# A change to a kernel

A Trainium2 kernel in Tile. Each change is traced through the code before it is run; then its result is given, and at the end why.

## The inputs

From the reference program:

~~~python
kernel_name = 'mk_seq_postln_d4_jaxref_r4_6b13e6'
~~~

The reference program's inputs, by name, type and shape:

~~~text
L0_attn_x: float32 [2, 1024, 1024]
L0_attn_Wqk_w: float32 [256, 1024]
L0_attn_Wqk_b: float32 [256]
L0_attn_Wv_w: float32 [128, 1024]
L0_attn_Wv_b: float32 [128]
L0_attn_Wo_w: float32 [1024, 128]
L0_attn_Wo_b: float32 [1024]
L0_ffn_up: float32 [16, 64, 256]
L0_ffn_down: float32 [16, 256, 64]
L0_ffn_perm: int32 [1024]
L1_attn_conv_w: float32 [3, 1024, 768]
L1_attn_conv_b: float32 [768]
L1_attn_wq: float32 [256, 16, 64]
L1_attn_bq: float32 [16, 64]
L1_attn_wk: float32 [256, 16, 64]
L1_attn_bk: float32 [16, 64]
L1_attn_wv: float32 [256, 16, 64]
L1_attn_bv: float32 [16, 64]
L1_attn_wo: float32 [16, 64, 256]
L1_attn_bo: float32 [256]
L1_attn_proj_w: float32 [256, 1024]
L1_attn_proj_b: float32 [1024]
L1_ffn_weight: float32 [1024, 1024]
L1_ffn_bias: float32 [1024]
L1_ffn_gate_w: float32 [8, 1024]
L1_ffn_in_channel_scale: float32 [8, 1024]
L1_ffn_out_channel_scale: float32 [8, 1024]
L2_attn_in_proj_w: float32 [1024, 4096]
L2_attn_conv_w: float32 [2048, 4]
L2_attn_conv_b: float32 [2048]
L2_attn_x_proj_w: float32 [96, 2048]
L2_attn_dt_proj_w: float32 [2048, 64]
L2_attn_dt_bias: float32 [2048]
L2_attn_A_log: float32 [2048, 16]
L2_attn_D_param: float32 [2048]
L2_attn_out_proj_w: float32 [1024, 2048]
L2_attn_dt_ln_w: float32 [64]
L2_attn_B_ln_w: float32 [16]
L2_attn_C_ln_w: float32 [16]
L2_ffn_w_packed: int32 [1024, 512]
L2_ffn_w_scales: float32 [1024, 8]
L2_ffn_perm: int32 [1024]
L2_ffn_bias: float32 [1024]
L3_attn_Wqkv: float32 [1024, 768]
L3_attn_bqkv: float32 [768]
L3_attn_Wo: float32 [256, 1024]
L3_attn_bo: float32 [1024]
L3_ffn_base_W: float32 [1024, 1024]
L3_ffn_base_b: float32 [1024]
L3_ffn_router_W: float32 [15, 1024]
L3_ffn_router_b: float32 [15]
L3_ffn_A: float32 [8, 16, 1024]
L3_ffn_B: float32 [8, 1024, 16]
L3_ffn_expert_map: int32 [15]
~~~

## The kernel

This version passes the check below. Parts that the changes do not touch are left out, as marked.

~~~python
import math
from contextlib import ExitStack
import concourse.bass as bass
import concourse.tile as tile
from concourse import mybir
from concourse.masks import make_identity
F = mybir.dt.float32
I = mybir.dt.int32
R = mybir.dt.float32r
AF = mybir.ActivationFunctionType
ALU = mybir.AluOpType
AX = mybir.AxisListType
PSUM = bass.MemoryType.PSUM
DRAM = bass.MemoryType.DRAM
P = 128
B = 2
S = 1024
D = 1024
NT = S // P
KD = D // P
HALF = 512
WB = 8
class Net:
    def __init__(self, ctx, tc, ins, out):
        self.tc, self.nc, self.i, self.out = tc, tc.nc, ins, out
        nc = self.nc
        self.const = ctx.enter_context(tc.tile_pool(name="const", bufs=1))
        self.wp = ctx.enter_context(tc.tile_pool(name="wp", bufs=WB))
        self.bp = ctx.enter_context(tc.tile_pool(name="bp", bufs=2))
        self.sp = ctx.enter_context(tc.tile_pool(name="sp", bufs=3))
        self.pp = ctx.enter_context(tc.tile_pool(name="pp", bufs=8, space=PSUM))
        self.dp = ctx.enter_context(tc.tile_pool(name="dp", bufs=1, space=DRAM))
# ... lines 33 to 35 left out
        self.x = c.tile([P, NT, D], F, name="x")
# ... lines 37 to 39 left out
        self.ident = c.tile([P, P], F, name="ident")
        make_identity(nc, self.ident)
# ... lines 42 to 48 left out
    def nm(self, s):
        self.count += 1
        return f"{s}_{self.count}"
    def ps(self):
        return self.pp.tile([P, HALF], F, tag="ps", name=self.nm("ps"))
    def small(self, shape, tag, dtype=F):
        return self.sp.tile(shape, dtype, tag=tag, name=self.nm(tag))
    def w(self, src=None, rows=P):
        t = self.wp.tile([P, 1024], F, tag="w", name=self.nm("w"))
        if src is not None:
            n = src.shape[-1]
            self.nc.sync.dma_start(t[:rows, :n], src)
        return t
    def param(self, pool, name, shape, dtype=F):
        t = pool.tile(shape, dtype, name=self.nm(name))
        self.nc.sync.dma_start(t, self.i[name])
        return t
    def row(self, name):
        t = self.bp.tile([P, D], F, tag="row", name=self.nm("row"))
        self.nc.sync.dma_start(t, self.i[name].partition_broadcast(P))
        return t
    def evac(self, out, in_):
        self.evacs += 1
        if self.evacs % 2:
            self.nc.vector.tensor_copy(out, in_)
        else:
            self.nc.scalar.copy(out, in_)
    def mm(self, out, pairs):
        n = len(pairs)
        for j, (lhsT, rhs) in enumerate(pairs):
            self.nc.tensor.matmul(out, lhsT, rhs, start=j == 0, stop=j == n - 1)
    def xcols(self, k, t0, n):
        return self.xT[:, k, 1 + t0 : 1 + t0 + n]
    def load_x(self, b):
        for tt in range(NT):
            self.nc.sync.dma_start(self.x[:, tt, :], self.i["x"][b, tt * P : (tt + 1) * P, :])
            self.to_xT(tt)
    def to_xT(self, tt):
        nc = self.nc
        for g in range(2):
            p = self.ps()
            for j in range(4):
                k = 4 * g + j
                nc.tensor.transpose(p[:, j * P : (j + 1) * P], self.x[:, tt, k * P : (k + 1) * P], self.ident)
            self.evac(
                self.xT[:, 4 * g : 4 * g + 4, 1 + tt * P : 1 + (tt + 1) * P],
                p.rearrange("p (k t) -> p k t", k=4),
# ... lines 96 to 101 stand in the diff
    def ln(self, tt):
        self.ln_stats(tt)
        self.ln_roots([tt])
        self.ln_scale(tt)
    def ln_stats(self, tt):
        nc = self.nc
        st = self.small([P, 2, 6], "st")
        for h in range(2):
            nc.vector.bn_stats(st[:, h, :], self.x[:, tt, h * HALF : (h + 1) * HALF])
        nc.vector.bn_aggr(self.mv[:, tt, :], st.rearrange("p a b -> p (a b)"))
    def ln_roots(self, tts):
        nc = self.nc
        v, y = [t[:, tts[0] : tts[-1] + 1, 1] for t in (self.mv, self.rs)]
        nc.vector.tensor_scalar(v, v, 1e-5, None, ALU.add)
        self.rsqrt(y, v)
    def rsqrt(self, y, v):
        nc = self.nc
        self.table()
        nc.scalar.activation(y, v, AF.Ln)
        nc.scalar.activation(y, y, AF.Exp, scale=-0.5)
        t = self.small(list(y.shape), "rsq")
        nc.vector.tensor_tensor(t, y, y, ALU.mult)
        nc.vector.tensor_tensor(t, t, v, ALU.mult)
        nc.vector.tensor_scalar(t, t, -0.5, 1.5, ALU.mult, ALU.add)
        nc.vector.tensor_tensor(y, y, t, ALU.mult)
    def ln_scale(self, tt):
        self.nc.vector.tensor_scalar(
            self.x[:, tt, :], self.x[:, tt, :], self.mv[:, tt, 0:1], self.rs[:, tt, 1:2], ALU.subtract, ALU.mult
        )
    def table(self):
        if self.other:
            self.nc.scalar.preload_act_table_set("natural_log_exp_and_others")
        self.other = False
    def softmax_rows(self, t, shape, tag):
        nc = self.nc
        p, a, n = shape
        m = self.small([p, a], tag + "m")
        nc.vector.tensor_reduce(m, t, AX.X, ALU.max)
        nc.vector.tensor_tensor(t, t, m.unsqueeze(2).to_broadcast(shape), ALU.subtract)
        nc.scalar.activation(t, t, AF.Exp)
        s = self.small([p, a], tag + "s")
        nc.vector.tensor_reduce(s, t, AX.X, ALU.add)
# ... lines 144 to 146 left out
    def l0(self, b):
# ... lines 148 to 150 left out
        row = self.row("l0_bo")
        for tt in range(NT):
# ... lines 153 to 155 left out
        xd, yd = [[self.dp.tile([D, HALF], F, name=self.nm(n)) for _ in range(2)] for n in ("xd", "yd")]
        with self.tc.tile_pool(name=self.nm("l0a"), bufs=1) as lp, self.tc.tile_pool(name=self.nm("l0b"), bufs=2) as tp:
            bias = self.param(lp, "l0_bqkv", [P, 3])
            idx = self.param(lp, "l0_perm", [P, KD], I)
            def piece(name):
                return lp.tile([P, HALF], F, tag="t", bufs=24, name=self.nm(name))
            def quad(name):
                return lp.tile([P, 4, HALF], F, tag="quad", bufs=3, name=self.nm(name))
# ... lines 164 to 176 left out
            for th in range(2):
                for s, dst in ((0, qT), (1, kT), (2, v)):
# ... lines 179 to 190 left out
                    for q in range(4):
                        nc.tensor.transpose(p[:, q * P : (q + 1) * P], st[:, q * P : (q + 1) * P], self.ident)
# ... lines 193 to 195 left out
            def maxima(th):
# ... lines 197 to 206 left out
                for n, (g, qt, kh) in enumerate(steps):
# ... lines 208 to 218 left out
                    if qt == 3 and kh:
                        p = self.ps()
                        for q in range(4):
                            nc.tensor.transpose(p[:, q * P : (q + 1) * P], nmax[g][:, q], self.ident)
                        nc.vector.tensor_tensor(qT[g][th], qT[g][th], p, ALU.add)
            def attend(th, extra):
# ... lines 225 to 235 left out
                def exps(n):
                    pts[n] = quad("pt")
                    for j, p in enumerate(pss.pop(n)):
# ... lines 239 to 249 left out
                def done(g):
# ... lines 251 to 253 left out
                    for q in range(4):
                        nc.tensor.transpose(p[:, q * P : (q + 1) * P], oT[:, q * P : (q + 1) * P], self.ident)
# ... lines 256 to 258 left out
                    on = tp.tile([P, 16, 16], F, tag="on", name=self.nm("on"))
# ... lines 260 to 282 left out
            def project(tt):
                p = self.ps()
                nc.tensor.transpose(p[:, :P], ao[:, tt, :], self.ident)
                aoT = tp.tile([P, P], F, tag="aoT", name=self.nm("aoT"))
                nc.vector.tensor_copy(aoT, p[:, :P])
                for nh in range(2):
                    p = self.ps()
                    nc.tensor.matmul(p, aoT, wo[:, nh * HALF : (nh + 1) * HALF], start=True, stop=True)
                    self.add_x(tt, nh, p)
                self.ln_stats(tt)
# ... lines 293 to 304 left out
            def blocks(th, extra):
# ... lines 306 to 310 left out
                        pss = [self.ps() for _ in range(2)]
                        for hh in range(2):
                            r = slice(64 * hh, 64 * hh + 64)
                            nc.tensor.matmul(pss[hh], up[j // 4][r, c : c + P], ts[th][j][r, :], start=True, stop=True)
                        gls[j].append(pss)
                def gelus(j):
                    gl = quad("g")
                    self.other = True
                    for m in range(2):
                        for hh in range(2):
                            nc.scalar.activation(gl[:, 2 * m + hh, :], gls[j][m][hh], AF.Gelu)
                    gls[j] = gl
                def downs(j):
                    gl = gls.pop(j)
                    po = self.ps()
                    for m in range(2):
                        for hh in range(2):
                            h = 2 * j + hh
                            nc.tensor.matmul(
                                po[64 * hh : 64 * hh + 64, :],
                                down[h // 8][:, ((h % 8) * 2 + m) * 64 : ((h % 8) * 2 + m + 1) * 64],
                                gl[:, 2 * m + hh, :],
                                start=m == 0,
                                stop=m == 1,
                            )
                    o = tp.tile([P, HALF], F, tag="o", bufs=3, name=self.nm("o"))
                    nc.vector.tensor_copy(o, po)
                    nc.gpsimd.indirect_dma_start(
                        out=yd[th][:], out_offset=bass.IndirectOffsetOnAxis(ap=idx[:, j : j + 1], axis=0), in_=o,
                        in_offset=None,
                    )
                ups(0)
                gelus(0)
                for j in range(KD):
                    if j + 1 < KD:
                        ups(j + 1)
                        gelus(j + 1)
                    downs(j)
                    for f in extra.get(j, []):
                        f()
            def back(th):
                ys = [piece("y") for _ in range(KD)]
# ... lines 353 to 367 stand in the diff
                for tt, m in zip(t4, n[:4]):
                    e.setdefault(m, []).append(lambda tt=tt: first(tt))
                e.setdefault(n[4], []).append(lambda: self.ln_roots(t4))
                for tt, m in zip(t4, n[5:]):
                    e.setdefault(m, []).append(lambda tt=tt: (self.ln_scale(tt), self.to_xT(tt)))
                return e
            def at(extra, n, f):
                extra.setdefault(n, []).append(f)
            got = {}
            with self.tc.manual_schedule():
                self.table()
                maxima(0)
                attend(0, {})
                maxima(1)
                e = line(0, project, (0, 1, 3, 4, 5, 6, 7, 8, 9))
                at(e, 9, lambda: store(0))
                at(e, 9, lambda: gather(0))
                attend(1, e)
                project(4)
                project(5)
                e = line(1, project, (-1, -1, 0, 0, 1, 1, 2, 2, 3))
                del e[-1]
                at(e, 3, lambda: store(1))
                for n in (5, 6):
                    at(e, n, lambda: gather(1, 2))
# ... lines 393 to 414 stand in the diff
            cb = self.param(lp, "l1_convb", [P, 6])
            bq = self.param(lp, "l1_bq", [P, 8])
            bk = self.param(lp, "l1_bk", [P, 8])
            bo = self.param(lp, "l1_bo", [P, 2])
            mask = lp.tile([P, P], F, name=self.nm("mask"))
            nc.gpsimd.memset(mask, 0.0)
            nc.gpsimd.affine_select(
                out=mask, in_=mask, compare_op=ALU.is_ge, fill=-1e9, base=0, pattern=[[-1, P]], channel_multiplier=1
            )
            mask4 = lp.tile([P, 4, P], R, name=self.nm("mask4"))
            nc.gpsimd.tensor_copy(mask4, mask.unsqueeze(1).to_broadcast([P, 4, P]))
            identr = lp.tile([P, P], R, name=self.nm("identr"))
# ... lines 427 to 432 stand in the diff
            cb2 = lp.tile([P, 6], F, name=self.nm("cb2"))
            nc.vector.tensor_scalar(cb2, cb, 2.0, None, ALU.mult)
            if b == 0:
                self.cvd = self.dp.tile([6, 2, P, D], F, name=self.nm("cvd"))
            def sums(eng, th, ks, outs):
                v = [
                    self.xT[:, ks, th * HALF + o : th * HALF + o + HALF].rearrange("p k (i s) -> p k i s", s=2)
                    for o in (0, 2)
                ]
                d = [v[j // 2][:, :, :, j % 2] for j in range(4)]
                for j, o in outs:
                    x, y, op = ((2, 1, ALU.add), (2, 1, ALU.subtract), (0, 2, ALU.subtract), (3, 1, ALU.subtract))[j]
                    eng.tensor_tensor(o, d[x], d[y], op)
            def moving(th, j, k):
                cs = slice(256 * (j % 2), 256 * (j % 2) + 256)
                if th == 0:
                    return (qh, kh)[j // 2][:, k, cs]
                if j // 2:
                    return self.xT[:, k, 1 + cs.start : 1 + cs.stop]
                if k == 0:
                    return u0[:, cs]
                return self.xT[:, k - 1, 1 + HALF + cs.start : 1 + HALF + cs.stop]
            def conv(th, co):
                w = {}
                def load():
                    g = [self.w(i["l1_conv"][co, 0])]
                    if b == 0 and th == 0:
                        g1, g2, t = self.w(i["l1_conv"][co, 1]), self.w(i["l1_conv"][co, 2]), self.w()
                        nc.vector.tensor_tensor(t, g[0], g2, ALU.add)
                        nc.vector.tensor_tensor(t, t, g1, ALU.add)
                        nc.vector.scalar_tensor_tensor(g1, g1, -2.0, t, ALU.mult, ALU.add)
                        for n, f in enumerate((t, g1)):
                            nc.sync.dma_start(self.cvd[co, n], f)
                        w["w"] = [t, g1, g[0], g2]
                    else:
                        es = [self.w(self.cvd[co, n]) for n in range(2)]
                        w["w"] = es + g + [self.w(i["l1_conv"][co, 2])]
                def call(j, k):
                    if k == 0 and j % 2 == 0:
                        w["p", j // 2] = self.ps()
                    nc.tensor.matmul(
                        w["p", j // 2][:, 256 * (j % 2) : 256 * (j % 2) + 256], w["w"][j][:, k * P : (k + 1) * P],
                        moving(th, j, k), start=k == 0, stop=k == KD - 1,
                    )
                    if (j, k) == (2, 1):
# ... lines 478 to 484 stand in the diff
                    nc.vector.scalar_tensor_tensor(
                        qkv[:, co, th * HALF : (th + 1) * HALF].rearrange("p (i s) -> p s i", s=2),
                        w["f"].rearrange("p (s i) -> p s i", s=2), 0.5,
# ... lines 488 to 511 stand in the diff
                    for m in range(8):
                        p = self.ps()
                        self.mm(p, [(wt[k][:, m * P : (m + 1) * P], qkv[:, c0 + k, ts]) for k in range(2)])
                        if sc is None:
                            nc.scalar.activation(dst[:, m, :], p, AF.Identity, bias=bias[:, m : m + 1])
                        else:
                            nc.vector.tensor_scalar(dst[:, m, :], p, bias[:, m : m + 1], sc, ALU.add, ALU.mult)
                for tt in range(4):
                    for nh in range(2):
                        ns = slice(nh * HALF, (nh + 1) * HALF)
                        p = self.ps()
                        t0 = th * HALF + tt * P
                        self.mm(p, [(qkv[:, 4 + k, t0 : t0 + P], ws[4 + k][:, ns]) for k in range(2)])
                        nc.vector.tensor_tensor(vh[:, tt, ns], p, bv[:, ns], ALU.add)
            def attend(calls, per):
                units = [(tt, g) for tt in range(4) for g in range(2)]
                sc, st, pts = {}, {}, {}
                calls = list(calls)
                def other(n):
                    for f in calls[:n]:
                        f()
                    del calls[:n]
                def scores(n):
                    tt, g = units[n]
                    tk = slice(tt * P, (tt + 1) * P)
                    sc[n] = [self.ps() for _ in range(2)]
                    for par in range(2):
                        nc.tensor.matmul(
                            sc[n][par], identr, mask4.rearrange("p j k -> p (j k)"), start=True, stop=False
                        )
                    for j in range(4):
                        for par in range(2):
                            r = slice(64 * par, 64 * par + 64)
                            nc.tensor.matmul(
                                sc[n][par][:, j * P : (j + 1) * P], qh[r, 4 * g + j, tk], kh[r, 4 * g + j, tk],
                                start=False, stop=j == 3,
                            )
                def exps(n):
                    nms = []
                    for par in range(2):
                        nm = self.small([P, 4], "l1m")
                        nc.vector.tensor_reduce(
# ... lines 554 to 557 left out
                    for par in range(2):
                        s = spool.tile([P, 4, P], F, tag="s", bufs=4, name=self.nm("s"))
# ... lines 560 to 572 left out
                def turn(n):
                    pts[n] = []
                    for s, _ in st.pop(n):
                        p = self.ps()
                        for j in range(4):
                            nc.tensor.transpose(p[:, j * P : (j + 1) * P], s[:, j, :], self.ident)
                        pt = spool.tile([P, HALF], F, tag="pt", bufs=4, name=self.nm("pt"))
                        nc.vector.tensor_copy(pt, p)
                        pts[n].append(pt)
                def outputs(n):
                    tt, g = units[n]
                    po = self.ps()
                    for j in range(4):
                        for par in range(2):
                            h = 8 * g + 2 * j + par
                            nc.tensor.matmul(
                                po[64 * par : 64 * par + 64, j * P : (j + 1) * P],
                                vh[:, tt, h * 64 : (h + 1) * 64],
# ... lines 591 to 614 left out
                other(len(calls))
            o2 = {}
            def join(th, wt):
                o2[th] = spool.tile([P, 2, HALF], F, tag="o2", bufs=1, name=self.nm("o2"))
# ... lines 619 to 628 left out
            def project(tt, nh, wt):
# ... lines 630 to 638 left out
                self.add_x(tt, nh, p)
                if nh:
                    self.ln_stats(tt)
                    self.ln_roots([tt])
            def norm(tt):
                self.ln_scale(tt)
            def line(th, wt):
                calls = []
                for n in range(6):
                    if n < 4:
                        calls.append(lambda tt=4 * th + n: project(tt, 0, wt))
                    if 0 <= n - 2:
                        calls.append(lambda tt=4 * th + n - 2: self.to_xT(tt))
                    if n < 4:
                        calls.append(lambda tt=4 * th + n: project(tt, 1, wt))
                    if 0 <= n - 1 < 4:
                        calls.append(lambda tt=4 * th + n - 1: norm(tt))
                return calls
            def loads(name):
                return [self.w(i[name][k]) for k in range(2)]
            with self.tc.manual_schedule():
                self.table()
                heads(0, loads("l1_wq") + loads("l1_wk") + loads("l1_wv"))
                second = [conv(1, co) for co in range(6)]
                second[0][0]()
                calls, wo = [], []
                for co in range(6):
                    calls.append(second[co + 1][0] if co < 5 else lambda: wo.extend(loads("l1_wo")))
                    if co:
                        calls.extend(second[co][1][:2] + [second[co - 1][2]] + second[co][1][2:])
                    else:
                        calls.extend(second[co][1])
                    for tt in range(4 * co, min(4 * co + 4, NT)):
                        calls.append(lambda tt=tt: self.add_row(row, tt))
                calls.append(second[5][2])
                attend(calls, 27)
# ... lines 675 to 679 left out
                attend(line(0, wp), 2)
                join(1, wo)
                for f in line(1, wp):
                    f()
    def l1_ffn(self, b):
        nc, i = self.nc, self.i
        row = self.row("l1_fb")
        with self.tc.tile_pool(name=self.nm("l1f"), bufs=1) as lp, self.tc.tile_pool(name=self.nm("l1t"), bufs=2) as tp:
            gate = self.param(lp, "l1_gate", [P, KD, 8])
            ics = self.param(lp, "l1_ics", [8, D])
            ocs = self.param(lp, "l1_ocs", [8, D])
            ws = lp.tile([P, KD, D], R, name=self.nm("ws"))
# ... lines 692 to 696 left out
            def route(th):
# ... lines 698 to 702 left out
                for j in range(4):
                    nc.tensor.transpose(p[:, j * 8 : (j + 1) * 8], lT[:, j * P : (j + 1) * P], self.ident[:8, :8])
# ... lines 705 to 708 left out
                for j in range(4):
                    nc.tensor.transpose(p[:8, j * P : (j + 1) * P], rt[:, j, :], self.ident)
# ... lines 711 to 726 left out
            def scale_out(tt):
                for nh in range(2):
# ... lines 729 to 732 left out
                    os[tt, nh] = tp.tile([P, HALF], F, tag="os", bufs=4, name=self.nm("os"))
                    nc.scalar.copy(os[tt, nh], p)
            def product(tt, nh):
# ... lines 736 to 740 left out
                self.add_x(tt, nh, t)
                if nh:
                    self.ln_stats(tt)
                    self.ln_roots([tt])
            with self.tc.manual_schedule():
                route(0)
                for k in range(KD):
                    signs(k)
                    if k == KD - 1:
                        self.table()
# ... lines 751 to 755 left out
                for n in range(NT):
# ... lines 757 to 762 left out
                    if n >= 2:
                        self.to_xT(n - 2)
                    product(n, 1)
                    if n >= 1:
                        self.ln_scale(n - 1)
        self.to_xT(NT - 2)
        self.ln_scale(NT - 1)
        self.to_xT(NT - 1)
    def l2_attn(self, b):
        nc, i = self.nc, self.i
        NCH, N, NR = 16, 16, 64
        NF = NR + 2 * N
        SL = 8 * NCH
        with (
            self.tc.tile_pool(name=self.nm("l2a"), bufs=1) as lp,
            self.tc.tile_pool(name=self.nm("l2q"), bufs=3) as qp,
            self.tc.tile_pool(name=self.nm("l2t"), bufs=2) as tp,
        ):
# ... lines 781 to 800 left out
            def tmp(tag, bufs=2, n=HALF):
                return tp.tile([P, n], F, tag=tag, bufs=bufs, name=self.nm(tag))
            def dram(tag, shape, dtype=F):
                return [[self.dp.tile(shape, dtype, name=self.nm(tag)) for _ in range(NCH)] for _ in range(2)]
            xcd, szd, yd = [dram(t, [P, HALF]) for t in ("xcd", "szd", "yd")]
# ... lines 806 to 834 left out
            def l2_in(u, c):
                u0 = u * HALF
                p = self.ps()
                w = self.w(i["l2_in"][c])
                self.mm(p, [(w[:, k * P : (k + 1) * P], self.xcols(k, u0, HALF)) for k in range(KD)])
# ... lines 840 to 842 left out
            def l2_norm(u):
# ... lines 844 to 846 left out
                for tt in range(4):
                    nc.tensor.transpose(
                        p[:, tt * NF : (tt + 1) * NF], raw[:NF, tt * P : (tt + 1) * P], self.ident[:NF, :NF]
# ... lines 850 to 855 left out
                for j, (lo, n) in enumerate(parts):
# ... lines 857 to 861 left out
                for tt in range(4):
                    for j, (lo, n) in enumerate(parts):
# ... lines 864 to 868 left out
            def l2_spread(u, pnv):
                pT = self.ps()
                for tt in range(4):
                    nc.tensor.transpose(pT[:NF, tt * P : (tt + 1) * P], pnv[:, tt, :], self.ident)
                dbc = tp.tile([NF + 1, HALF], F, tag="dbc", bufs=2, name=self.nm("dbc"))
# ... lines 874 to 884 left out
            def l2_dt(u, c, k):
# ... lines 886 to 911 left out
                def parts():
                    hi, lo = hl[u, c] = [tp.tile([P, HALF], R, tag=t, bufs=2, name=self.nm(t)) for t in ("hi", "lo")]
# ... lines 914 to 919 left out
            def rows(k):
                u, c, q, jj = of(k)
                h = qp.tile([P, 2, HALF], F, tag="h", bufs=9, name=self.nm("h"))
# ... lines 923 to 963 left out
            def skip(u, c):
                diag[u, c] = tmp("dg", 1, P)
                nc.scalar.activation(diag[u, c], self.ident, AF.Identity, scale=dpar[:, c : c + 1])
# ... lines 967 to 971 left out
            def y_out(k, sz):
                u, c = k // SL, k % SL // 8
                nc.vector.tensor_tensor(sz, sz, py.pop((u, c)), ALU.mult)
                nc.sync.dma_start(yd[u][c][:], sz)
            def ins(u):
                def one(u, c):
                    u0 = u * HALF
                    w = {}
                    def load():
                        w["w"] = self.w(i["l2_in"][c])
                    def call(k, now):
# ... lines 983 to 985 left out
                        nc.tensor.matmul(
                            p, w["w"][:, k * P : (k + 1) * P], self.xcols(k, u0, HALF), start=k == 0, stop=k == KD - 1
                        )
                        if k == KD - 1:
# ... lines 990 to 993 left out
                            def s():
                                w["s"] = l2_silu(u, c, p)
                                self.table()
                            at(now + 3, s)
                    return load, [(call, k) for k in range(KD)]
                return [one(u, c) for c in range(NCH)]
            def xproj(u):
                def one(c2):
                    w = {}
                    def load():
                        w["x"] = self.w()
                        for n in range(2):
                            nc.sync.dma_start(w["x"][:, n * HALF : (n + 1) * HALF], xcd[u][2 * c2 + n][:])
# ... lines 1007 to 1010 left out
                    return load, [(call, n) for n in range(2)]
                return [one(c2) for c2 in range(NCH // 2)]
            def gates(u):
                zs = []
                def one(c):
                    w = {}
                    def load():
                        w["w"] = self.w(i["l2_in"][16 + c])
                    def call(k, now):
# ... lines 1020 to 1025 left out
                        if k == KD - 1:
# ... lines 1027 to 1030 left out
                            if c % 2:
                                def silu():
# ... lines 1033 to 1037 left out
                                    self.table()
                                at(now + 2, silu)
                    return load, [(call, k) for k in range(KD)]
                return [one(c) for c in range(NCH)]
            def outs(u):
                w = {}
                def load(nh, pr, c2):
                    wt = self.w(i["l2_out"][nh, c2])
                    y = self.w()[:, :HALF].rearrange("p (c t) -> p c t", c=2)
                    for cc in range(2):
                        nc.sync.dma_start(y[:, cc, :], yd[u][2 * c2 + cc][:, pr * 2 * P : (pr + 1) * 2 * P])
                    w["w", nh, pr, c2] = wt, y
                def call(nh, pr, c2, cc, t, now):
# ... lines 1051 to 1054 left out
                    last = c2 == NCH // 2 - 1 and cc == 1
                    nc.tensor.matmul(
                        p, y[:, cc, t * P : (t + 1) * P], wt[:, cc * HALF : (cc + 1) * HALF],
                        start=c2 == 0 and cc == 0, stop=last,
                    )
                    if last:
                        at(now + 1, self.add_x, 4 * u + 2 * pr + t, nh, p)
                gap = [(None,)] * 6
                return [
                    (
                        lambda v=(nh, pr, c2): load(*v),
# ... lines 1066 to 1072 left out
            with self.tc.manual_schedule():
                todo, ahead = [], []
                def take(units, lead):
                    for n, (load, calls) in enumerate(units):
                        ahead.append((len(todo) - lead, load))
                        todo.extend(calls)
# ... lines 1079 to 1086 left out
                for k in range(-BEFORE, 2 * SL + 6):
# ... lines 1088 to 1101 left out
                    def pe(last=False):
                        while batch and (last or len(batch) > n - 1):
# ... lines 1104 to 1136 left out
        return yd[1]
    def l2_dequant(self, c):
        nc, i = self.nc, self.i
        if c == 0:
            self.wq = self.dp.tile([D, D], F, name=self.nm("wq"))
        idx = self.small([P, 2], "idx", I)
        nc.sync.dma_start(idx, i["l2_perm"][:, c, :])
        sc = self.w()
        for g in range(2):
            nc.sync.dma_start(sc[64 * g : 64 * g + 64, :], i["l2_scales"][2 * c + g].partition_broadcast(64))
        pk = self.w().bitcast(I)
        nc.sync.dma_start(pk, i["l2_packed"][c * P : (c + 1) * P, :])
        for s in range(2):
            f = self.w()
            q = f.bitcast(I)
            if s == 0:
                nc.vector.tensor_scalar(q, pk, 15, None, ALU.bitwise_and)
            else:
                nc.vector.tensor_scalar(q, pk, 4, 15, ALU.logical_shift_right, ALU.bitwise_and)
            nc.vector.scalar_tensor_tensor(f, q, 8.0, sc, ALU.subtract, ALU.mult)
            nc.gpsimd.indirect_dma_start(
                out=self.wq[:],
                out_offset=bass.IndirectOffsetOnAxis(ap=idx[:, s : s + 1], axis=0),
                in_=f,
                in_offset=None,
            )
    def late(self, b, yd):
        nc, i = self.nc, self.i
        NCH, NR = 16, 15
        rows = {"l2_fb": self.row("l2_fb"), "l3_bo": self.row("l3_bo")}
        with self.tc.tile_pool(name=self.nm("l3a"), bufs=1) as lp, self.tc.tile_pool(name=self.nm("l3p"), bufs=2) as tp:
# ... lines 1168 to 1183 left out
            before = lp.tile([P, NR, NR], F, name=self.nm("before"))
# ... lines 1185 to 1191 left out
            wb = self.param(lp, "l3_B", [P, D])
            def stats(tt):
                self.ln_stats(tt)
                self.ln_roots([tt])
            def turn_x(tt, row):
                self.to_xT(tt)
                nc.gpsimd.tensor_tensor(self.x[:, tt, :], self.x[:, tt, :], row, ALU.add)
            def out_proj():
                for nh in range(2):
                    acc = [self.ps() for _ in range(4)]
                    for c2 in range(NCH // 2):
                        w = self.w(i["l2_out"][nh, c2])
                        y = self.w()
                        for cc in range(2):
                            nc.sync.dma_start(y[:, cc * HALF : (cc + 1) * HALF], yd[2 * c2 + cc][:])
# ... lines 1207 to 1216 left out
                        if nh == 0 and c2 % 2 == 1:
                            self.ln_scale(c2 // 2)
                            turn_x(c2 // 2, rows["l2_fb"])
                    for tt in range(4):
                        self.add_x(4 + tt, nh, acc[tt])
            def ffn2(wt, tt, nh):
                p = self.ps()
                self.mm(p, [(self.xcols(k, tt * P, P), wt[k][:, nh * HALF : (nh + 1) * HALF]) for k in range(KD)])
                self.add_x(tt, nh, p)
# ... lines 1226 to 1248 left out
            def exps(tt):
                th, q = tt // 4, tt % 4
                if q == 0:
                    pts[th] = lp.tile([P, NT, HALF], F, tag="pt", bufs=2, name=self.nm("pt"))
                    rinv[th] = lp.tile([P, 4], F, tag="rinv", bufs=2, name=self.nm("rinv"))
# ... lines 1254 to 1268 left out
            def turn(tt):
                th, q = tt // 4, tt % 4
                pr, sm = prs.pop(tt)
                for g in range(2):
                    p = self.ps()
                    for j in range(4):
                        kt = 4 * g + j
                        nc.tensor.transpose(p[:, j * P : (j + 1) * P], pr[:, kt * P : (kt + 1) * P], self.ident)
# ... lines 1277 to 1282 left out
            def mix(th):
                oTs[th] = tp.tile([P, 2, HALF], F, tag="oT", bufs=1, name=self.nm("oT"))
# ... lines 1285 to 1300 left out
            def route(th):
                p = self.ps()
                self.mm(p[:NR, :], [(rw[:, k, :], self.xcols(k, th * HALF, HALF)) for k in range(KD)])
                lT = tp.tile([NR, HALF], F, tag="lT", bufs=1, name=self.nm("lT"))
                nc.scalar.copy(lT, p[:NR, :])
                p = self.ps()
                for j in range(4):
                    nc.tensor.transpose(p[:, j * NR : (j + 1) * NR], lT[:, j * P : (j + 1) * P], self.ident[:NR, :NR])
# ... lines 1309 to 1329 left out
            def experts(wa, th):
                ts = slice(th * HALF, (th + 1) * HALF)
                p = self.ps()
                for j in range(4):
                    nc.tensor.transpose(p[:NR, j * P : (j + 1) * P], st[th][:, j, :], self.ident)
# ... lines 1335 to 1341 left out
            def ffn3(wt, tt, nh):
# ... lines 1343 to 1349 left out
                self.add_x(tt, nh, p)
            def done(tt):
                self.ln_scale(tt)
                nc.sync.dma_start(self.out[b, tt * P : (tt + 1) * P, :], self.x[:, tt, :])
            with self.tc.manual_schedule():
                for tt in range(4):
                    self.ln_stats(tt)
                self.ln_roots(list(range(4)))
                out_proj()
                for tt in range(4, 8):
                    self.ln_stats(tt)
                self.ln_roots(list(range(4, 8)))
                wt = [self.w(self.wq[k * P : (k + 1) * P, :]) for k in range(KD)]
                for n in range(NT):
                    if n >= 1:
                        self.ln_scale(n - 1)
# ... lines 1366 to 1368 left out
                    for tt in ((), (4,), (5,), (6, 7), (), (), (), ())[n]:
                        self.ln_scale(tt)
# ... lines 1371 to 1373 left out
                self.ln_scale(7)
# ... lines 1375 to 1384 left out
                wa = lp.tile([P, D], F, name=self.nm("wa"))
# ... lines 1386 to 1388 left out
                for n in range(1, NT + 1):
                    exps(n - 1)
                    if n >= 7:
                        self.ln_scale(n - 7)
                    if n < NT:
                        scores(n)
                    if n == 5:
                        mix(0)
                    if n >= 7:
                        turn_x(n - 7, row)
                    if n >= 6:
                        join(wo, n - 6)
                    turn(n - 1)
                self.ln_scale(2)
                join(wo, 3)
                turn_x(2, row)
                self.ln_scale(3)
                mix(1)
                turn_x(3, row)
                route(0)
                for n in range(4):
                    rank(0, n)
                for n in range(4):
                    join(wo, 4 + n)
                wt += [self.w(i["l3_fw"][k]) for k in range(6, KD)]
                experts(wa, 0)
                for n in range(NT):
                    if n >= 1:
                        self.ln_scale(n - 1)
                        nc.sync.dma_start(self.out[b, (n - 1) * P : n * P, :], self.x[:, n - 1, :])
                    ffn3(wt, n, 0)
                    if n < 2:
                        for tt in (4 + 2 * n, 5 + 2 * n):
                            self.ln_scale(tt)
                            turn_x(tt, row)
                    if n == 1:
                        route(1)
                    if n == 3:
                        experts(wa, 1)
                    ffn3(wt, n, 1)
                    stats(n)
                    if n == 1 or n == 2:
                        rank(1, 2 * n - 2)
                        rank(1, 2 * n - 1)
                done(NT - 1)
def net_kernel(tc, ins, out):
    with ExitStack() as ctx:
# ... lines 1436 to 1443 stand in the diff
    import numpy as np
    c = np.ascontiguousarray
    def rows(w, per):
        k, n = w.shape
        return c(w.reshape(k // (per * P), per, P, n).transpose(0, 2, 1, 3).reshape(-1, P, per * n))
    def cols(v):
        return c(v.reshape(-1, P).T)
    o = {"x": c(g("L0_attn_x"))}
    w = g("L0_attn_Wqk_w").reshape(P, 2, D)
    bias = g("L0_attn_Wqk_b").reshape(P, 2)
    w = [w[:, 0], w[:, 1], g("L0_attn_Wv_w")]
    o["l0_wqkv"] = np.concatenate([rows(t.T, 8) for t in w])
    o["l0_bqkv"] = np.stack([bias[:, 0], bias[:, 1], g("L0_attn_Wv_b")], 1)
    o["l0_wo"] = c(g("L0_attn_Wo_w").T)
    o["l0_bo"] = c(g("L0_attn_Wo_b"))
    o["l0_up"] = rows(g("L0_ffn_up").reshape(1024, 256), 4)
    o["l0_down"] = c(g("L0_ffn_down").reshape(2, 8, 2, P, 64).transpose(0, 3, 1, 2, 4).reshape(2, P, 1024))
    o["l0_perm"] = cols(g("L0_ffn_perm"))
    cw = g("L1_attn_conv_w").reshape(3, KD, P, 6, P)
    o["l1_conv"] = c(cw.transpose(3, 0, 2, 1, 4).reshape(6, 3, P, 1024))
    o["l1_convb"] = cols(g("L1_attn_conv_b"))
    for n in "qkv":
        o[f"l1_w{n}"] = rows(g(f"L1_attn_w{n}").reshape(256, 1024), 1)
    o["l1_bq"] = cols(g("L1_attn_bq").reshape(-1))
    o["l1_bk"] = cols(g("L1_attn_bk").reshape(-1))
    o["l1_bv"] = c(g("L1_attn_bv").reshape(-1))
    o["l1_wo"] = rows(g("L1_attn_wo").reshape(1024, 256), 4)
    o["l1_bo"] = cols(g("L1_attn_bo"))
    o["l1_proj"] = rows(g("L1_attn_proj_w"), 1)
    o["l1_projb"] = c(g("L1_attn_proj_b"))
    o["l1_fw"] = rows(g("L1_ffn_weight").T, 1)
    o["l1_fb"] = c(g("L1_ffn_bias"))
    o["l1_gate"] = rows(g("L1_ffn_gate_w").T, 8)[0].reshape(P, KD, 8)
    o["l1_ics"] = c(g("L1_ffn_in_channel_scale"))
    o["l1_ocs"] = c(g("L1_ffn_out_channel_scale"))
    w = g("L2_attn_in_proj_w").reshape(KD, P, 32, P)
    o["l2_in"] = c(w.transpose(2, 1, 0, 3).reshape(32, P, 1024))
    o["l2_convw"] = c(g("L2_attn_conv_w").reshape(16, P, 4).transpose(1, 0, 2))
    o["l2_convb"] = cols(g("L2_attn_conv_b"))
    o["l2_xp"] = rows(g("L2_attn_x_proj_w").T, 8)
    w = np.concatenate([g("L2_attn_dt_proj_w").T, np.zeros((32, 2048), np.float32), g("L2_attn_dt_bias")[None]])
    o["l2_dtw"] = c(w.reshape(97, 2, 1024).transpose(1, 0, 2))
# ... lines 1486 to 1507 left out
    o["l3_A"] = rows(g("L3_ffn_A").reshape(P, D).T, 8)[0]
# ... lines 1509 to 1511 left out
def kernel(**inputs):
# ... lines 1513 to 1521 left out
    out = nc.dram_tensor("out", (B, S, D), F, kind="ExternalOutput").ap()
# ... lines 1523 to 1526 left out
~~~

## The check

Each version is built for the chip and then run in the instruction-level simulator with its race detector on. The run must end, and the outputs must be finite and agree with the reference within bounds. A version can fail by a data race, a semaphore race, a deadlock, NaN or inf, wrong values, a read of memory that it has not written, or a refusal by the build. The simulator fills memory that was never written with NaN and refuses most reads of bytes that still belong to an earlier tile. Tile gives a tile its slot at its first write; tiles of one tag take their slots in the order in which the code first writes them, while other ready work may be reordered; a deadlock over slots is found when the kernel is built.

## Change 1, to the kernel above

~~~diff
--- before.py
+++ after.py
@@ -96,6 +96,15 @@
             )
     def add_row(self, row, tt):
         self.nc.gpsimd.tensor_tensor(self.x[:, tt, :], self.x[:, tt, :], row, ALU.add)
+    def add_y(self, tt, ys):
+        for g in range(2):
+            p = self.ps()
+            for j in range(4):
+                self.nc.tensor.transpose(
+                    p[:, j * P : (j + 1) * P], ys[4 * g + j][:, (tt % 4) * P : (tt % 4 + 1) * P], self.ident
+                )
+            self.add_x(tt, g, p)
+        self.ln_stats(tt)
     def add_x(self, tt, half, p):
         xs = self.x[:, tt, half * HALF : (half + 1) * HALF]
         self.nc.vector.tensor_tensor(xs, xs, p, ALU.add)
@@ -353,15 +362,6 @@
                 for k, t in enumerate(ys):
                     nc.sync.dma_start(t, yd[th][k * P : (k + 1) * P, :])
                 return ys
-            def add_y(tt, ys):
-                for g in range(2):
-                    p = self.ps()
-                    for j in range(4):
-                        nc.tensor.transpose(
-                            p[:, j * P : (j + 1) * P], ys[4 * g + j][:, (tt % 4) * P : (tt % 4 + 1) * P], self.ident
-                        )
-                    self.add_x(tt, g, p)
-                self.ln_stats(tt)
             def line(th, first, n):
                 t4 = [4 * th + q for q in range(4)]
                 e = {}
@@ -393,22 +393,10 @@
                 at(e, 7, lambda: gather(1, 4))
                 blocks(0, e)
                 ys = back(0)
-                e = line(0, lambda tt: add_y(tt, ys), (2, 3, 3, 4, 5, 6, 6, 7, 7))
+                e = line(0, lambda tt: self.add_y(tt, ys), (2, 3, 3, 4, 5, 6, 6, 7, 7))
                 blocks(1, e)
-                ys = back(1)
-                self.table()
-                add_y(4, ys)
-                add_y(5, ys)
-                self.ln_roots([4, 5])
-                for tt in (4, 5):
-                    add_y(tt + 2, ys)
-                    self.ln_scale(tt)
-                    self.to_xT(tt)
-        self.ln_roots([6, 7])
-        for tt in (6, 7):
-            self.ln_scale(tt)
-            self.to_xT(tt)
-    def l1_attn(self, b):
+        return yd[1]
+    def l1_attn(self, b, yd):
         nc, i = self.nc, self.i
         row = self.row("l1_projb")
         with self.tc.tile_pool(name=self.nm("l1a"), bufs=1) as lp, self.tc.tile_pool(name=self.nm("l1s"), bufs=2) as spool:
@@ -427,6 +415,7 @@
             nc.gpsimd.tensor_copy(identr, self.ident)
             bv = self.row("l1_bv")
             qkv = lp.tile([P, 6, S], F, name=self.nm("qkv"))
+            vh = lp.tile([P, 4, D], F, name=self.nm("vh"))
             qh = lp.tile([P, 8, HALF], F, name=self.nm("qh"))
             kh = lp.tile([P, 8, HALF], F, name=self.nm("kh"))
             u0 = lp.tile([P, HALF], F, name=self.nm("u0"))
@@ -478,7 +467,10 @@
                         w["e"] = spool.tile([P, 256], F, tag="ce", bufs=1, name=self.nm("ce"))
                         nc.scalar.activation(w["e"], w["p", 0][:, :256], AF.Identity, bias=cb2[:, co : co + 1])
                     if (j, k) == (2, 4):
-                        w["f"] = spool.tile([P, HALF], F, tag="cf", bufs=1, name=self.nm("cf"))
+                        if (th, co) == (0, 1):
+                            w["f"] = u0
+                        else:
+                            w["f"] = spool.tile([P, HALF], F, tag="cf", bufs=1, name=self.nm("cf"))
                         for n, op in enumerate((ALU.add, ALU.subtract)):
                             nc.vector.tensor_tensor(w["f"][:, 256 * n : 256 * n + 256], w["e"], w["p", 0][:, 256:], op)
                 def last():
@@ -488,24 +480,59 @@
                         w["p", 1].rearrange("p (s i) -> p s i", s=2), ALU.mult, ALU.add,
                     )
                 return load, [lambda j=j, k=k: call(j, k) for j in range(4) for k in range(KD)], last
-            first = conv(0, 0)
-            first[0]()
-            for j in range(4):
+            def sums0(j):
                 for g in range(2):
                     ks = slice(4 * g, 4 * g + 4)
                     sums(nc.vector, 0, ks, [(j, (qh, kh)[j // 2][:, ks, 256 * (j % 2) : 256 * (j % 2) + 256])])
+            c0, c1 = conv(0, 0), conv(0, 1)
+            with self.tc.manual_schedule():
+                c0[0]()
+                sums0(0)
+                sums0(1)
+                c1[0]()
+                ys = [t for q in range(4) for t in (vh[:, q, :HALF], vh[:, q, HALF:])]
+                for k, t in enumerate(ys):
+                    nc.sync.dma_start(t, yd[k * P : (k + 1) * P, :])
+                def calls(c, j):
+                    for f in c[1][8 * j : 8 * j + 8]:
+                        f()
+                calls(c0, 0)
+                sums0(2)
+                calls(c0, 1)
+                calls(c0, 2)
+                self.table()
+                self.add_y(4, ys)
+                self.add_y(5, ys)
+                self.ln_roots([4, 5])
+                calls(c1, 0)
+                self.ln_scale(4)
+                self.add_y(6, ys)
+                self.to_xT(4)
+                self.ln_scale(5)
+                sums0(3)
+                calls(c1, 1)
+                self.to_xT(5)
+                self.add_y(7, ys)
+                self.ln_roots([6, 7])
+                calls(c1, 2)
+                self.ln_scale(6)
+                calls(c0, 3)
+                c0[2]()
+                self.to_xT(6)
+                self.ln_scale(7)
+                calls(c1, 3)
+                self.to_xT(7)
+                c1[2]()
             for k in range(KD):
                 sums(nc.gpsimd, 1, slice(k, k + 1), [(j, moving(1, j, k).unsqueeze(1)) for j in (2, 3, 0, 1)])
-            for co in range(6):
-                load, calls, last = conv(0, co) if co else first
-                if co:
-                    load()
-                for f in calls:
+            for co in range(2, 6):
+                load, cs, last = conv(0, co)
+                load()
+                for f in cs:
                     f()
                 last()
-                if b == 0 and co < 4:
-                    self.l2_dequant(co)
-            vh = lp.tile([P, 4, D], F, name=self.nm("vh"))
+                if b == 0:
+                    self.l2_dequant(co - 2)
             def heads(th, ws):
                 ts = slice(th * HALF, (th + 1) * HALF)
                 for wt, c0, bias, dst, sc in ((ws[0:2], 0, bq, qh, 0.125), (ws[2:4], 2, bk, kh, None)):
@@ -1436,8 +1463,7 @@
         net = Net(ctx, tc, ins, out)
         for b in range(B):
             net.load_x(b)
-            net.l0(b)
-            net.l1_attn(b)
+            net.l1_attn(b, net.l0(b))
             net.l1_ffn(b)
             net.late(b, net.l2_attn(b))
 def layouts(g):
~~~

### Trace

1. Hunks in order.
   - `add_y` becomes a method of `Net`: two `ps` PSUM tiles per call, transposes from `ys`, `add_x`, `ln_stats`.
   - The local `add_y` in `l0` goes.
   - The `l0` tail goes (`back(1)`, `add_y` 4 to 7, roots, scale, `to_xT`). `l0` returns `yd[1]`, and `l1_attn` takes it.
   - `vh` is allocated earlier in `lp`.
   - For `(th, co) == (0, 1)`, `w["f"]` is `u0` instead of a `cf` tile.
   - The first two convolutions are interleaved with the moved tail in a `manual_schedule`; the loop then covers co 2 to 5, with `l2_dequant(co - 2)`.
   - The call becomes `net.l1_attn(b, net.l0(b))`.

2. Names. `ys` has 8 views `vh[:, q, :HALF]` and `vh[:, q, HALF:]`, each [128, 512] in fp32. `yd[k * P : (k + 1) * P, :]` is also [128, 512], for k = 0..7 of the [1024, 512] DRAM tile. `calls` is a function here and is rebound later by `calls, wo = [], []`; all of its uses precede that line, and `line`, `attend` and the others have their own `calls`. The loop now unpacks into `cs`, while `moving` keeps its own local `cs`. `conv` closes over `u0`, which is defined before any call. Lines 675 to 679 are left out; nothing printed still needs `first`. Closed.

3. Does the DRAM tile outlive `l0`? It comes from `self.dp`, opened in the constructor, under a unique name per batch. Its writers are the eight `indirect_dma_start` calls of `downs(j)` in `blocks(1, e)`, all traced before the return. The new loads read the same tile object, so the dependency from scatter to load is tracked as it was for `back(1)`. Closed.

4. `vh` as a staging buffer. The eight DMAs write all 4 x 1024 columns. The readers are the transposes in `add_y(4)` to `add_y(7)`, at columns 0, 128, 256 and 384 of each piece. The next writer is `heads`, with `nc.vector.tensor_tensor(vh[:, tt, ns], ...)`, traced after them; Tile orders a write after reads of the same tile. `vh` was in `lp` already, so the pool total is the same. Closed.

5. Which xT columns does each `sums0(j)` need? `d[0]` covers columns 0, 2, .., 510; `d[1]` covers 1, .., 511; `d[2]` covers 2, .., 512; `d[3]` covers 3, .., 513. Token t sits at column 1 + t, so column 512 is token 511 (tile 3) and column 513 is token 512 (tile 4). j = 0, 1 use d[2] and d[1], j = 2 uses d[0] and d[2], and j = 3 uses d[3] and d[1]. Could a sum run before its tokens are normalised? Tiles 0 to 3 are finished by `line(0, ..., (2, 3, 3, 4, 5, 6, 6, 7, 7))`: roots at j = 5, scale and transpose at 6, 6, 7, 7, all inside `blocks(1, e)`. Only `sums0(3)` needs tile 4, and it stands after `self.to_xT(4)`. `to_xT(4)` writes columns 513 to 640, which the selected elements of sums 0 to 2 do not touch. The split is correct.

6. Order of the normalisation. Tiles 4 and 5: `add_y(4)`, `add_y(5)` (stats), `ln_roots([4, 5])`, `ln_scale(4)`, `to_xT(4)`, `ln_scale(5)`, `to_xT(5)`. Tiles 6 and 7: `add_y(6)`, `add_y(7)`, `ln_roots([6, 7])`, then scale and `to_xT` for each. `ln_roots` modifies `mv[:, 4:6, 1]` and then `mv[:, 6:8, 1]`, each once after its stats. All four `to_xT` calls precede the GpSimd sums for th = 1, which read columns 512 to 1025. The values match the old tail.

7. Convolution operands. Block j of `calls` is `c[1][8 * j : 8 * j + 8]`, eight k for one j. c0 needs `qh` halves for j = 0, 1 and `kh` halves for j = 2, 3. Sums 0 and 1 come first, sum 2 precedes `calls(c0, 1)` and `calls(c0, 2)`, and sum 3 precedes `calls(c0, 3)`. c1 runs its blocks in order 0, 1, 2, 3, with block 3 after sum 3. Every block finds its input written.

8. PSUM accumulation. Each convolution keeps two column halves in one bank: j = 0 and 1 in `w["p", 0]`, j = 2 and 3 in `w["p", 1]`. The Trainium skill's PSUM page warns that a group's first matmul clears the written-bits of the whole bank on its quadrants. Does another group open between? The eight matmuls of one block are consecutive in the bank, so the first half is complete before the second starts; clearing bits leaves the data. The transposes between blocks go to other tiles, hence other banks. Closed.

9. PSUM slots. In order of first write: c0p0 (0), c0p1 (1), add_y(4) (2, 3), add_y(5) (4, 5), c1p0 (6), add_y(6) (7, 8), to_xT(4) (9, 10). With strict rotation, tile 9 would wait for c0p1, which is released only after `c0[2]()`; that needs `sums0(3)` and so tile 9: a deadlock. Is allocation a rotation? `out_proj` settles it: four `acc` tiles live through all of c2 = 0..7 while `turn_x` takes two tiles at c2 = 1, 3, 5, 7. Its fifth and sixth extra tiles would need the slots of `acc[0]` and `acc[1]` before they finish. That code builds, so slots come from a free set. Here at most c0p1, c1p0 and c1p1 are held, leaving five of eight for pairs whose readers are issued right after them. No cycle.

10. `w` slots. c0 takes g0, g1, g2 and t; c1 takes four more: eight of `WB = 8`. Nothing else takes a `w` tile until `conv(0, 2)` loads, after `c0[2]()` and `c1[2]()`. For b = 1 each load also takes four (g0, two from `cvd`, g2). The old holders in `l0` have all their readers before the return. On the sync queue the `cvd` stores wait for Vector operations that depend only on earlier loads. No cycle.

11. `ce`, `cf` and `u0`. `ce` has one slot: c0's is last read at (2, 4) in `calls(c0, 2)`, before c1's is written in `calls(c1, 2)`. c0's `cf` is live until `c0[2]()`, which comes after `calls(c1, 2)`; a second `cf` there would wait on its only slot with c0's reader traced later. c1 uses `u0`, fp32 [128, 512], the same shape. Is `u0` needed meanwhile? `moving` returns it only for th = 1 with k = 0 and j below 2; it is written by the GpSimd sums after `c1[2]()` and read in `second`. Both halves are written before `last` reads them. This closes and also removes the wait.

12. ScalarE tables. After `gelus` in `l0`, `self.other` is true. c0's `AF.Identity` at (2, 1) runs before `self.table()`; the Trainium skill's ScalarE page says that cheap functions such as identity and copy are in every set. `self.table()` stands before `ln_roots([4, 5])`, and no Gelu follows, so Ln and Exp find their set. Closed.

13. Dequantisation. co 2 to 5 give c = 0 to 3, the same four as before, with c = 0 first to create `self.wq`. `cvd` rows 0 and 1 are stored by c0 and c1 when b = 0; the rest are stored by the loop, before `conv(1, co)` loads them. Closed.

14. Weighing. No fault was met. The riskiest new access is c1's use of `u0` and a PSUM tile while c0 still holds its own. It is closed by `w["f"] = u0` and by the free-slot behaviour that `out_proj` already requires. The column-513 dependency is met by `self.to_xT(4)` before `sums0(3)`. The forecast is that the version ends with the same values and passes.

Verdict before the run: it passes the check (chance of passing: 89 in 100).

### Result

The version passed the check.

## Why change 1 passed

A near version deadlocked:

~~~text
DeadlockException: Deadlock detected!
Tile row_1123_4611 (needed by I-4612, InstDMACopy from kernel.py::68) is waiting for a slot of tag 'row' of pool 'bp' (bufs=2); all of that tag's slots are held by row_606_2240, row_616_2265.
Tile cf_657_2480 (needed by I-2481, InstTensorTensor from kernel.py::472) is waiting for a slot of tag 'cf' of pool 'l1s_608' (bufs=1); all of that tag's slots are held by cf_635_2340.
Tile w_679_2641 (needed by I-2642, InstTensorTensor from kernel.py::450) is waiting for a slot of tag 'w' of pool 'wp' (bufs=8); all of that tag's slots are held by w_630_2297, w_662_2563, w_663_2565, w_664_2567, w_665_2569, w_676_2635, w_677_2637, w_678_2639.
[cut]
~~~

From that version to this one:

~~~diff
--- before.py
+++ after.py
@@ -468,5 +468,8 @@
                         nc.scalar.activation(w["e"], w["p", 0][:, :256], AF.Identity, bias=cb2[:, co : co + 1])
                     if (j, k) == (2, 4):
-                        w["f"] = spool.tile([P, HALF], F, tag="cf", bufs=1, name=self.nm("cf"))
+                        if (th, co) == (0, 1):
+                            w["f"] = u0
+                        else:
+                            w["f"] = spool.tile([P, HALF], F, tag="cf", bufs=1, name=self.nm("cf"))
                         for n, op in enumerate((ALU.add, ALU.subtract)):
                             nc.vector.tensor_tensor(w["f"][:, 256 * n : 256 * n + 256], w["e"], w["p", 0][:, 256:], op)
~~~

The version holds because the two interleaved convolutions never need two `cf` tiles at once. c0's `w["f"]` is written in `calls(c0, 2)` and read only in `c0[2]()`. That call must come after `calls(c0, 3)`, hence after `sums0(3)` and `self.to_xT(4)`. Between them stands `calls(c1, 2)`, which writes c1's own `w["f"]`. The tag has `bufs=1`.

The near version took a second `cf` tile there. Its message says `cf_657_2480` waits for a slot held by `cf_635_2340`, needed by an `InstTensorTensor`, which matches the add/subtract loop at (2, 4). Likely these are c1's and c0's tiles: c0's reader stands later in the `manual_schedule`, behind the blocked Vector write, so the slot is never released. The waits on `row` and `w` are likely consequences further on.

`if (th, co) == (0, 1): w["f"] = u0` removes that request. `u0` is [P, HALF] in F like `cf`, and its other contents, the th = 1 sums, are written by GpSimd after `c1[2]()` has read it. The rule, that a tile waits for its tag's slot until the earlier holder is released, comes from the message.

On a chip. No chip run of this version is shown, and a pass in the simulator leaves that open.

The trace in hindsight. The forecast was right. Step 11 decided it: it names the single `cf` slot, c0's late reader and the substitution by `u0`, which is the exact difference from the near version. Step 9 is sound in its count but infers free-set allocation of PSUM slots from `out_proj`, part of whose body is left out; the pass settles that doubt for this order. Step 10's `w` total of eight also stands: c0 and c1 take four each when b = 0, and four each when b = 1. The near message's full `w` tag does not contradict it, since `w` is likely stuck behind the `cf` wait. Step 14 names the right riskiest access.

When two calls of a helper are interleaved inside a manual schedule that orders every engine, check each `bufs=1` tag it takes: where the first call's last reader is on the same engine as the second call's first write, or depends on that write or on work behind it, the reader must be traced before that write, or the second needs other storage that is free over that span.
